# A change to a kernel

A Trainium2 kernel in Tile. Each change is traced through the code before it is run; then its result is given, and at the end why.

## The inputs

The reference program's inputs, by name, type and shape:

~~~text
x: float32 [2, 128, 64, 64]
L0_conv_embed_w: float32 [128, 128]
L0_conv_embed_b: float32 [128]
L0_conv_outc_w: float32 [128, 128]
L0_conv_outc_b: float32 [128]
L0_conv_ln_g: float32 [2, 128]
L0_conv_ln_b: float32 [2, 128]
L0_conv_in_w: float32 [2, 512, 128]
L0_conv_conv_w: float32 [2, 256, 1, 4]
L0_conv_conv_b: float32 [2, 256]
L0_conv_xproj_w: float32 [2, 40, 256]
L0_conv_dtproj_w: float32 [2, 256, 8]
L0_conv_dtproj_b: float32 [2, 256]
L0_conv_A_log: float32 [2, 256, 16]
L0_conv_ssm_D: float32 [2, 256]
L0_conv_mout_w: float32 [2, 128, 256]
L0_conv_ffn_w1: float32 [2, 512, 128]
L0_conv_ffn_b1: float32 [2, 512]
L0_conv_ffn_w2: float32 [2, 128, 512]
L0_conv_ffn_b2: float32 [2, 128]
L1_conv_Wq: float32 [128, 128, 3, 3]
L1_conv_bq: float32 [128]
L1_conv_Wk: float32 [128, 128, 3, 3]
L1_conv_bk: float32 [128]
L1_conv_Wv: float32 [128, 128, 3, 3]
L1_conv_bv: float32 [128]
L1_conv_Wo: float32 [128, 128, 1, 1]
L1_conv_bo: float32 [128]
L2_conv_wq: float32 [128, 128]
L2_conv_bq: float32 [128]
L2_conv_wk: float32 [128, 128]
L2_conv_bk: float32 [128]
L2_conv_wv: float32 [128, 128]
L2_conv_bv: float32 [128]
L2_conv_gamma: float32 [1]
L3_conv_conv_w: float32 [4, 128, 128, 3, 3]
L3_conv_conv_b: float32 [4, 128]
L3_conv_attn_in_w: float32 [384, 128]
L3_conv_attn_in_b: float32 [384]
L3_conv_attn_out_w: float32 [128, 128]
L3_conv_attn_out_b: float32 [128]
L3_conv_ln_g: float32 [128]
L3_conv_ln_b: float32 [128]
L3_conv_fus_w: float32 [128, 512]
L3_conv_fus_b: float32 [128]
~~~

## The kernel

This version passes the check below. Parts that the changes do not touch are left out, as marked.

~~~python
from contextlib import ExitStack
import concourse.bass as bass
from concourse import mybir
from concourse._compat import with_exitstack
F32 = mybir.dt.float32
AF = mybir.ActivationFunctionType
ALU = mybir.AluOpType
AX = mybir.AxisListType
PSUM = bass.MemoryType.PSUM
ACT = mybir.EngineType.Activation
B, C, H, W = 2, 128, 64, 64
N = H * W
P = 128
CH = 512
NCH = N // CH
RPC = CH // W
# ... lines 17 to 26 left out
NS = len(SCALES)
# ... lines 28 to 53 left out
def tile_conv_seq(ctx: ExitStack, tc, x, consts, vecs, wemb, wlay, wconv, wdt, wqkv, wsmall, wms, out):
# ... lines 55 to 58 left out
    xt = kp.tile([P, B, H + 2, W + 2], F32, name="xt")
    nc.sync.dma_start(kc, consts)
    nc.sync.dma_start(vec, vecs)
    def xv(b, c):
        return xt[:, b, 1 + c * RPC : 1 + (c + 1) * RPC, 1 : W + 1]
    def rows(ap):
        return ap.rearrange("p (h w) -> p h w", w=W)
    for b in range(B):
# ... lines 67 to 69 left out
        nc.gpsimd.memset(xt[:, b, 1 : H + 1, W + 1 : W + 2], 0.0)
# ... lines 71 to 80 left out
    def pick(row, k, m=P):
        return ident[:k, row : row + 1].to_broadcast([k, m])
    layers, scans = ctx.enter_context(ExitStack()), ctx.enter_context(ExitStack())
    with tc.manual_schedule(), ExitStack() as s:
        wp = layers.enter_context(tc.tile_pool(name="l0w", bufs=1))
        spl = layers.enter_context(tc.tile_pool(name="l0t", bufs=1))
        mm = layers.enter_context(tc.tile_pool(name="l0mm", bufs=2, space=PSUM))
        yp = layers.enter_context(tc.tile_pool(name="l0y", bufs=1, space=PSUM))
        sp = scans.enter_context(tc.tile_pool(name="l0s", bufs=1, side="right"))
# ... lines 90 to 95 left out
        nc.vector.tensor_reduce(sel, ident.rearrange("p (q m) -> p m q", q=4), AX.X, ALU.add)
        fsel = wp.tile([P, 4, 4, 32], F32, name="fsel")
        for g in range(4):
            nc.vector.tensor_copy(fsel[:, g], ident[:, 32 * g : 32 * g + 32].unsqueeze(1).to_broadcast([P, 4, 32]))
# ... lines 100 to 104 left out
        def load_layer(l):
            cw = sp.tile([P, KC + 1, DI], F32, name="cw", tag="h", bufs=5)
            nc.sync.dma_start(cw[:, KC, :], wlay[l][:, :DI])
            nc.sync.dma_start(cw[:, :KC, :].rearrange("p k d -> p (k d)"), wconv[l : l + 1, :].to_broadcast([P, KC * DI]))
# ... lines 109 to 143 left out
        def fold(which):
            g = [raws[which][:, :, k, :] for k in range(3)]
            lo, hi = (sp.tile([P, 3, 3, C], F32, name=n, tag="h", bufs=5) for n in ("ulo", "uhi"))
            tt, ts, stt = nc.vector.tensor_tensor, nc.vector.tensor_scalar, nc.vector.scalar_tensor_tensor
            tt(lo[:, 1], g[0], g[2], ALU.add)
            ts(lo[:, 1], lo[:, 1], -1.0 / 6, None, ALU.mult)
            stt(lo[:, 0], g[1], 1.0 / 6, lo[:, 1], ALU.mult, ALU.add)
            stt(lo[:, 1], g[1], -1.0 / 6, lo[:, 1], ALU.mult, ALU.add)
            stt(hi[:, 0], g[2], 4.0, g[0], ALU.mult, ALU.add)
            ts(hi[:, 0], hi[:, 0], 1.0 / 24, None, ALU.mult)
            stt(lo[:, 2], g[1], -1.0 / 12, hi[:, 0], ALU.mult, ALU.add)
            stt(hi[:, 0], g[1], 1.0 / 12, hi[:, 0], ALU.mult, ALU.add)
            ts(hi[:, 1], g[0], 0.25, None, ALU.mult)
            nc.vector.tensor_copy(hi[:, 2], g[2])
            for k, u in enumerate((lo, hi)):
                nc.sync.dma_start(ufold[which][:, 9 * k : 9 * k + 9, :], u.rearrange("p s y c -> p (s y) c"))
        items = [(b, l, c) for b in range(B) for l in range(NL) for c in range(NCH)]
        NI, NST, NSL = len(items), 8, 32
        st = [{} for _ in items]
        carries = {}
        prev_xn = [None]
        def has(i):
            return 0 <= i < NI
# ... lines 167 to 171 left out
        def mmt(name, p=P):
            return mm.tile([p, CH], F32, name=name, tag="mm")
        def embed(i):
            if items[i][1] == 0:
                st[i]["pe"] = mmt("pe")
                nc.tensor.matmul(st[i]["pe"], lhsT=we[:, 0, :], rhs=tv(i), start=True, stop=True)
        def embed_out(i):
            if items[i][1] == 0:
                nc.scalar.activation(tv(i), rows(st[i].pop("pe")), AF.Identity, bias=v1("embed_b"))
        def ln_centre(w, k, i):
            pc = w["pc", k] = mmt("pc")
            nc.tensor.matmul(pc, lhsT=cm, rhs=tv(i), start=True, stop=True)
        def ln_square(w, k, i):
            if "sq" not in w:
                w["sq"] = spl.tile([P, 2, CH], F32, name="sq", tag="sq")
                w["cen"] = spl.tile([P, 2, CH], F32, name="cen", tag="cen")
            pc = w.pop(("pc", k))
            nc.scalar.activation(w["sq"][:, k, :], pc, AF.Square)
            nc.scalar.copy(w["cen"][:, k, :], pc)
        def ln_var(w, n):
            var = w["var"] = mmt("var", 2)
# ... lines 193 to 195 left out
        def ln_eps(w, n):
            w["ve"] = spl.tile([2, CH], F32, name="ve", tag="ve")
            nc.scalar.activation(w["ve"][:n], w.pop("var")[:n], AF.Identity, bias=eps[:n])
        def ln_rs(w, n):
            w["rs"] = spl.tile([2, CH], F32, name="rs", tag="rs")
            nc.scalar.activation(w["rs"][:n], w["ve"][:n], AF.Ln)
            nc.scalar.activation(w["rs"][:n], w["rs"][:n], AF.Exp, scale=-0.5)
            w["nt"] = spl.tile([2, CH], F32, name="nt", tag="nt")
            nc.scalar.activation(w["nt"][:n], w["rs"][:n], AF.Square)
        def ln_newton(w, n):
            nt = w["nt"][:n]
            nc.gpsimd.tensor_tensor(nt, nt, w["ve"][:n], ALU.mult)
            nc.scalar.activation(nt, nt, AF.Identity, bias=c15[:n], scale=-0.5)
# ... lines 209 to 211 left out
        def ln_spread(w, k, n):
            w["pr", k] = mmt("pr")
            nc.tensor.matmul(w["pr", k], lhsT=pick(k, n), rhs=w["rs"][:n], start=True, stop=True)
        def ln_scale(w, k, i):
            cen = w["cen"][:, k, :]
            nc.vector.scalar_tensor_tensor(cen, cen, vl("ln_g", i), w.pop(("pr", k)), ALU.mult, ALU.mult)
        def ln_shift(w, k, i, second):
# ... lines 219 to 228 left out
            nc.scalar.activation(dst, w["cen"][:, k, :], AF.Identity, bias=vl("ln_b", i))
        def pu_taps(i, j, ks):
            w = st[i]
            if ks[0] == 0:
                if j == 0:
                    w["u"] = sp.tile([P, NJ, CH], F32, name="u", tag="u", bufs=3)
                w["pu"] = mmt("pu")
# ... lines 236 to 240 left out
        def pu_out(i, j):
            nc.scalar.activation(st[i]["u"][:, j, :], st[i].pop("pu"), AF.Identity, bias=vl("conv_b", i, j))
        def pz_mm(i, j):
# ... lines 244 to 246 left out
            st[i]["pz"] = mmt("pz")
            nc.tensor.matmul(st[i]["pz"], lhsT=wl[items[i][1]][:, at : at + P], rhs=st[i]["xn"][:, KC - 1 :], start=True, stop=True)
        def pz_out(i, j):
            nc.scalar.copy(st[i]["z"][:, j, :], st[i].pop("pz"))
# ... lines 251 to 254 left out
        def xproj(i):
            w = st[i]
            pd = w["pd"] = mmt("pd", NX)
# ... lines 258 to 260 left out
        def xproj_out(i):
            st[i]["dbl"] = sp.tile([NX, CH], F32, name="dbl", tag="dbl")
            nc.scalar.copy(st[i]["dbl"], st[i].pop("pd"))
        def spread_bc(i, k):
# ... lines 265 to 269 left out
            for q in range(4):
                src = dr[k * DS + 4 * q : k * DS + 4 * q + 4, :].rearrange("(o m) f -> o (m f)", o=1)
                nc.sync.dma_start(o[32 * q : 32 * q + 32].rearrange("p m f -> p (m f)"), src.to_broadcast([32, 4 * CH]))
        def dtproj(i, j):
            st[i]["pt", j] = mmt("pt")
            nc.tensor.matmul(st[i]["pt", j], lhsT=wd[items[i][1]][:, j * P : (j + 1) * P], rhs=st[i]["dbl"][:R], start=True, stop=True)
        def soft_plus(i):
            w = st[i]
            w["dt"] = sp.tile([P, NJ, CH], F32, name="dt", tag="dt", bufs=2)
            for j in range(NJ):
                nc.scalar.activation(w["dt"][:, j, :], w.pop(("pt", j)), AF.Softplus, bias=vl("dt_b", i, j))
# ... lines 281 to 295 left out
        def times_b(g):
            i, s_ = divmod(g, NST)
            h = st[i]["h", s_] = sp.tile([P, 4, CH], F32, name="h", tag="h", bufs=5)
            pdu = st[i].pop(("pdu", s_))
            nc.vector.tensor_tensor(h, st[i]["bc", 0], pdu.unsqueeze(1).to_broadcast([P, 4, CH]), ALU.mult)
        def decay(t):
# ... lines 302 to 305 left out
            nc.scalar.activation(da, st[i]["dtb", s_], AF.Exp, scale=am[items[i][1]][:, j, gg, m : m + 1])
        def scan(t):
# ... lines 308 to 314 left out
            h, da = st[i]["h", s_], st[i].pop(("da", s_, m))
            nc.vector.tensor_tensor_scan(h[:, m, :], da, h[:, m, :], carries[b, l][:, j, gg, m : m + 1], ALU.mult, ALU.add)
# ... lines 317 to 323 left out
                st[i]["py", j] = yp.tile([P, CH], F32, name="py", tag="y")
# ... lines 325 to 332 left out
        def y_out(i, j):
            u = st[i]["u"][:, j, :]
            nc.vector.scalar_tensor_tensor(u, u, vl("ssm_D", i, j), st[i].pop(("py", j)), ALU.mult, ALU.add)
        def gate(i):
            nc.gpsimd.tensor_tensor(st[i]["z"], st[i]["z"], st[i]["u"], ALU.mult)
        def mix_out(i):
            po = st[i]["po"] = mmt("po")
            for j in range(NJ):
                at = WL_MO + j * P
                nc.tensor.matmul(po, lhsT=wl[items[i][1]][:, at : at + P], rhs=st[i]["z"][:, j, :], start=(j == 0), stop=False)
            nc.tensor.matmul(po, lhsT=ident, rhs=tv(i), start=False, stop=True)
        def mix_add(i):
            nc.scalar.copy(tv(i), rows(st[i].pop("po")))
        def ffn_up(i, f):
            w = st[i]
            if f == 0:
                if i == NI - 1:
# ... lines 350 to 352 left out
            ph = mmt("ph")
# ... lines 354 to 359 left out
        def ffn_down(i, fs):
            if fs[0] == 0:
                st[i]["pf"] = mmt("pf")
# ... lines 363 to 367 left out
        def ffn_add(i):
# ... lines 369 to 372 left out
            nc.scalar.activation(tv(i), rows(st[i].pop("pf")), AF.Identity, bias=vl("ffn_b2", i))
        def out_mm(i):
            if items[i][1] == NL - 1:
                st[i]["po"] = mmt("po2")
                nc.tensor.matmul(st[i]["po"], lhsT=we[:, 1, :], rhs=tv(i), start=True, stop=False)
                nc.tensor.matmul(st[i]["po"], lhsT=ident, rhs=st[i].pop("xr"), start=False, stop=True)
        def out_add(i):
            if items[i][1] == NL - 1:
                nc.scalar.activation(tv(i), rows(st[i].pop("po")), AF.Identity, bias=v1("outc_b"))
            st[i].clear()
        def background(i):
# ... lines 384 to 391 left out
            if has(p):
                at(7, y_out, p, 1), at(7, gate, p)
                at(9, mix_out, p), at(11, mix_add, p)
# ... lines 395 to 430 left out
        NG, NT = NI * NST, NI * NSL
# ... lines 432 to 448 left out
        for i in range(-2, NI):
# ... lines 450 to 452 left out
        todo = background(NI)
        for t_ in range(8):
            slot(NI, todo, t_)
# ... lines 456 to 460 left out
        QG = 256
        NB, NTH = P // 32, N // P // 2
        NU = 8 * N // QG
        LAG = 14
        spa = s.enter_context(tc.tile_pool(name="ata", bufs=1, reuse_waits="tile", side="right"))
# ... lines 466 to 474 left out
        def load(which, half):
            slot = sta["ring"] = (sta.get("ring", -1) + 1) % 3
            where[which, half] = slot
            nc.sync.dma_start(uw[:, slot], ufold[which][:, 9 * half : 9 * half + 9, :])
        dlo = uw[:, 3].rearrange("p a c -> p (a c)").rearrange("p (s y j) -> p s y j", s=4, j=16)
        def inputs(r, cc):
# ... lines 481 to 483 left out
            def x1(k):
                return xt[:, b, 16 * cc : 16 * cc + 18, k : k + W - 3 : 4]
            tt, stt = nc.vector.tensor_tensor, nc.vector.scalar_tensor_tensor
            return [
                lambda: stt(d[0], x1(1), -4.0, x1(3), ALU.mult, ALU.add),
                lambda: stt(d[1], x1(2), -4.0, x1(4), ALU.mult, ALU.add),
                lambda: tt(d[0], d[1], d[0], ALU.subtract),
                lambda: stt(d[1], d[1], 2.0, d[0], ALU.mult, ALU.subtract),
                lambda: tt(d[2], x1(3), x1(1), ALU.subtract),
                lambda: tt(d[3], x1(4), x1(2), ALU.subtract),
                lambda: stt(d[2], d[2], -2.0, d[3], ALU.mult, ALU.add),
                lambda: stt(d[3], d[3], 2.0, d[2], ALU.mult, ALU.subtract),
                lambda: stt(d[4], x1(2), -5.0, x1(4), ALU.mult, ALU.add),
                lambda: stt(d[4], x1(0), 4.0, d[4], ALU.mult, ALU.add),
                lambda: stt(d[5], x1(3), -5.0, x1(5), ALU.mult, ALU.add),
                lambda: stt(d[5], x1(1), 4.0, d[5], ALU.mult, ALU.add),
# ... lines 500 to 518 left out
        def products(which):
            by = products_by(which)
            while True:
                try:
                    next(by)
                except StopIteration as end:
                    return end.value
        def outputs(pa, pb, dst, bias):
            tt, stt = nc.vector.tensor_tensor, nc.vector.scalar_tensor_tensor
            df = spa.tile([P, 2, QG], F32, name="df", tag="df")
            put(df[:, 0, :], pa[:, 0, :], bias)
            nc.scalar.copy(df[:, 1, :], pa[:, 1, :])
            tt(dst[0], df[:, 0, :], pa[:, 2, :], ALU.add)
            tt(dst[2], df[:, 1, :], pa[:, 3, :], ALU.add)
            tt(df, df, pa[:, 2:4, :], ALU.subtract)
            tt(dst[1], dst[2], pb[:, 0, :], ALU.add)
            stt(dst[2], dst[2], 4.0, dst[0], ALU.mult, ALU.add)
            tt(dst[0], dst[0], dst[1], ALU.add)
            stt(dst[1], df[:, 1, :], 2.0, df[:, 0, :], ALU.mult, ALU.add)
            stt(dst[3], df[:, 1, :], 8.0, df[:, 0, :], ALU.mult, ALU.add)
            tt(dst[3], dst[3], pb[:, 1, :], ALU.add)
        def dense(r, which, at, n, ps):
            w = WS_Q + which * C
            rhs = xt[:, runs[r][1], 1 + at // W : 1 + (at + n) // W, 1 : W + 1]
# ... lines 543 to 561 left out
        def turned(cc):
            for i in range(2):
                pt = psa.tile([P, 4, P], F32, name="pvt", tag="acc")
# ... lines 565 to 604 left out
        def exponentials(r, blk):
            scale = 1.0 if runs[r][0] else float(C) ** -0.5
            nm = spa.tile([P, 1], F32, name="nm", tag="nm", bufs=2)
            nc.vector.tensor_reduce(nm, sta["mx"], AX.X, ALU.max)
            nc.vector.tensor_scalar(nm, nm, -scale, None, ALU.mult)
            sm = sta["sm", r, blk] = spa.tile([P, 2], F32, name="sm", tag="sm", bufs=2)
            for hh in range(2):
                sc = sta["sc", r, blk, hh]
                nc.scalar.activation(sc, sc, AF.Exp, bias=nm, scale=scale, accum_out=sm[:, hh : hh + 1])
        def turn(r, blk, hh):
            grp, it = divmod(blk, 2)
            if hh == 0:
# ... lines 617 to 619 left out
                nc.vector.tensor_reduce(rec, sta.pop(("sm", r, blk)), AX.X, ALU.add)
                nc.vector.reciprocal(rec, rec)
            if it == 0:
                sta["pt", r, grp, hh] = sp.tile([P, QG // 32, NTH, 32], F32, name="pt", tag="pt", bufs=4)
            pt = sta["pt", r, grp, hh]
            tr = spa.tile([P, NB, NTH, 32], F32, name="tr", tag="tr", bufs=2)
            nc.vector.transpose(tr, sta.pop(("sc", r, blk, hh)).rearrange("p (t r f) -> p r t f", r=NB, f=32))
# ... lines 627 to 637 left out
        def product(r, u):
            grp, w = divmod(u, 8)
            if w == 0:
                sta["po", r, grp] = psa.tile([P, QG], F32, name="po", tag="acc")
# ... lines 642 to 654 left out
        def xg(r, grp):
            l, b = runs[r]
            if l:
                k = QG // W
                return xt[:, b, 1 + grp * k : 1 + (grp + 1) * k, 1 : W + 1]
            cc, i = divmod(grp, 4)
            return xt[:, b, 1 + 16 * cc : 17 + 16 * cc, 1 + i : W + 1 : 4]
        def divide(r, grp):
            on = sta["on", r, grp] = sp.tile([P, QG], F32, name="on", tag="on")
            nc.vector.tensor_tensor(on, sta.pop(("po", r, grp)), sta.pop(("rb", r, grp)), ALU.mult)
            if runs[r][0]:
                nc.vector.scalar_tensor_tensor(xg(r, grp), rows(on), v1("gamma"), xg(r, grp), ALU.mult, ALU.add)
# ... lines 667 to 670 left out
        def finish(r, grp):
            if not runs[r][0]:
                nc.vector.scalar_tensor_tensor(xg(r, grp), sta.pop(("p2", r, grp)).rearrange("p (h w) -> p h w", w=16), v1("bo1"), xg(r, grp), ALU.add, ALU.add)
# ... lines 674 to 681 left out
        def beginning():
            for which, half in ((0, LO), (0, HI), (1, LO)):
                load(which, half)
# ... lines 685 to 711 left out
        for k in range(8, 2 * NSL):
            if k == NSL:
                todo = background(NI + 1)
            for _ in range(int(beside[k - 8]) if k - 8 < len(beside) else 0):
                next(steps, None)
            slot(NI + k // NSL, todo, k % NSL)
# ... lines 718 to 721 left out
        sp = s.enter_context(tc.tile_pool(name="ats", bufs=1, reuse_waits="tile"))
# ... lines 723 to 768 left out
                elif u == LAG:
                    load(0, LO), load(0, HI)
                    if r == 0:
                        load(1, LO)
            if w == 7:
                in_turn(lambda r, u: finish_mm(r, u // 8), LAG + 9)
            in_turn(product, LAG)
            if w == 7:
                in_turn(lambda r, u: finish(r, u // 8), LAG + 9)
            if w in (3, 7):
                in_turn(lambda r, u: exponentials(r, u // 4), 3)
            if w in (1, 5):
                in_turn(lambda r, u: turn(r, u // 4, 0), 5)
            if w in (3, 7):
                in_turn(lambda r, u: turn(r, u // 4, 1), 7)
            if w == 2:
                in_turn(lambda r, u: diagonals(r, u // 8), 10)
            if w == 3:
                in_turn(lambda r, u: spread(r, u // 8), 11)
            if w == 5:
                in_turn(lambda r, u: divide(r, u // 8), LAG + 7)
            if now < NCC:
                turned(now)
            if r and now < NALL and u == LAG - 1:
                values(r)
    with ExitStack() as s, tc.manual_schedule():
        sp = s.enter_context(tc.tile_pool(name="mss", bufs=1, reuse_waits="tile"))
        mm = s.enter_context(tc.tile_pool(name="msmm", bufs=3, reuse_waits="tile", space=PSUM))
        pac = s.enter_context(tc.tile_pool(name="mspa", bufs=1, reuse_waits="tile", space=PSUM))
        pwp = s.enter_context(tc.tile_pool(name="mspw", bufs=1, reuse_waits="tile", space=PSUM))
        ws = sp.tile([P, NWS - NWA], F32, name="ws")
        nc.sync.dma_start(ws, wsmall[:, NWA:])
        spread = sp.tile([P, NS, P], F32, name="spread")
        spr = sp.tile([P, NS, NH], F32, name="spr")
        nc.vector.tensor_reduce(spr, ident.rearrange("p (s h t) -> p t h s", s=NS, h=NH), AX.X, ALU.add)
        for ti in range(NS):
            src = spr[:, ti, :].unsqueeze(2).to_broadcast([P, NH, HD])
            nc.vector.tensor_copy(spread[:, ti, :].rearrange("p (h d) -> p h d", h=NH), src)
        mean = sp.tile([P, 32], F32, name="mean")
        nc.vector.tensor_scalar(mean, ones[:, :32], 1.0 / P, None, ALU.mult)
        wout = ws[:, WS_OUT : WS_OUT + C]
        wt = sp.tile([P, C], F32, name="wt")
        wc = sp.tile([P, C], F32, name="wc")
        pt = mm.tile([P, CH], F32, name="pwt", tag="mm")
        nc.tensor.transpose(pt[:, :C], wout, ident)
        nc.scalar.copy(wt, pt[:, :C])
        pt = mm.tile([P, CH], F32, name="pwc", tag="mm")
        nc.tensor.matmul(pt[:, :C], lhsT=wt, rhs=cm, start=True, stop=True)
        nc.scalar.copy(wc, pt[:, :C])
        bcen = sp.tile([P, 1], F32, name="bcen")
        pt = mm.tile([P, CH], F32, name="pbc", tag="mm")
        nc.tensor.matmul(pt[:, :1], lhsT=cm, rhs=v1("attn_out_b"), start=True, stop=True)
        nc.scalar.copy(bcen, pt[:, :1])
        wfus = sp.tile([P, NS, C], F32, name="wfus")
        wf = ws[:, WS_FUS : WS_FUS + NS * C].rearrange("p (s c) -> p s c", s=NS)
        nc.vector.tensor_scalar(wfus, wf, v1("ln_g3"), None, ALU.mult)
        bfus = sp.tile([P, 1], F32, name="bfus")
        pt = mm.tile([P, CH], F32, name="pbf", tag="mm")
        for si in range(NS):
            nc.tensor.matmul(pt[:, :1], lhsT=wf[:, si, :], rhs=v1("ln_b3"), start=(si == 0), stop=(si == NS - 1))
        nc.vector.tensor_tensor(bfus, pt[:, :1], v1("fus_b"), ALU.add)
        eps = sp.tile([P, 1], F32, name="eps")
        nc.gpsimd.memset(eps, LN_EPS)
        c15 = sp.tile([P, 1], F32, name="c15")
        nc.gpsimd.memset(c15, 1.5)
        b4 = sp.tile([P, 1], F32, name="b4")
        nc.vector.tensor_scalar(b4, v1("conv_b3", 1), 0.25, None, ALU.mult)
        wgt = {}
        for si in (2, 3):
            wgt[si] = sp.tile([P, SCALES[si]], F32, name=f"wgt{si}")
            for k in range(SCALES[si]):
                w = (k + 0.5) / SCALES[si] - 0.5
                nc.gpsimd.memset(wgt[si][:, k : k + 1], w if w > 0 else w + 1.0)
        items = [(b, c) for b in range(B) for c in range(NCH)]
        NI = len(items)
        st = [{} for _ in items]
        low = {}
        coarse = {}
        def has(i):
            return 0 <= i < NI
# ... lines 849 to 854 stand in the diff
                hh = H // sc_
# ... lines 856 to 866 stand in the diff
            if r0 == 0:
                coarse["fl", si] = sp.tile([P, hh, hh], F32, name=f"fl_{si}", tag=f"fl{si}")
            rn = min(hh, CH // hh)
            pcv = mmt("pcs")[:, : rn * hh]
            xs = coarse["xs", si]
            for tap in range(9):
                dy, dx = divmod(tap, 3)
                nc.tensor.matmul(
                    pcv, lhsT=wm[:, si, tap, :], rhs=xs[:, r0 + dy : r0 + dy + rn, dx : dx + hh], start=(tap == 0), stop=(tap == 8)
                )
            dst = coarse["fl", si][:, r0 : r0 + rn, :]
            src = pcv.rearrange("p (h w) -> p h w", w=hh)
            if si == 1:
# ... lines 880 to 906 stand in the diff
            if not taps:
                return
            if taps[0] == 0:
                st[i]["pf"] = mmt("pf")
            for tap in taps:
                dy, dx = divmod(tap, 3)
                rhs = xt[:, b, c * RPC + dy : (c + 1) * RPC + dy, dx : dx + W]
                nc.tensor.matmul(st[i]["pf"], lhsT=wm[:, 0, tap, :], rhs=rhs, start=(tap == 0), stop=(tap == 8))
        def conv_out(i):
            nc.scalar.activation(st[i]["f"][:, 0, :], st[i].pop("pf"), AF.Identity, bias=v1("conv_b3", 0))
        def features(i):
            b, c = items[i]
            f = st[i]["f"] = sp.tile([P, NS, CH], F32, name="f", tag="f", bufs=3)
            fv, (lo, _) = rows(f[:, 1, :]), low[1]
            for k in range(2):
                far = 4 * c + 2 * k
                nc.gpsimd.tensor_scalar(fv[:, k::2, :], lo[:, 4 * c + 1 : 4 * c + 5, :], 3.0, None, ALU.mult)
                nc.gpsimd.tensor_tensor(fv[:, k::2, :], fv[:, k::2, :], lo[:, far : far + 4, :], ALU.add)
            for si in (2, 3):
                n, h = RPC // SCALES[si], SCALES[si] // 2
                shape = [P, n, h, W]
                fv, (lo, di) = f[:, si, :].rearrange("p (n k w) -> p n k w", n=n, w=W), low[si]
                for k in range(2):
                    half, r = fv[:, :, k * h : (k + 1) * h, :], n * c + k
                    w = wgt[si][:, k * h : (k + 1) * h].unsqueeze(1).unsqueeze(3).to_broadcast(shape)
                    nc.gpsimd.tensor_tensor(half, di[:, r : r + n, :].unsqueeze(2).to_broadcast(shape), w, ALU.mult)
                    nc.gpsimd.tensor_tensor(half, half, lo[:, r : r + n, :].unsqueeze(2).to_broadcast(shape), ALU.add)
        def project(i, m, si):
            pq = mmt("pqkv")
            at = WS_IN + m * C
            nc.tensor.matmul(pq, lhsT=ws[:, at : at + C], rhs=st[i]["f"][:, si, :], start=True, stop=True)
            if m == 1:
                st[i]["k", si] = pq
                return
            name = "qkv"[m]
            if m == 2:
                v = st[i]["v", si] = sp.tile([P, CH], F32, name="v", tag="v", bufs=5)
                nc.scalar.activation(v, pq, AF.Identity, bias=v1("attn_in_b", m))
                return
            if si == 0:
                st[i][name] = sp.tile([P, NS, CH], F32, name=name, tag=name)
            nc.scalar.activation(st[i][name][:, si, :], pq, AF.Identity, bias=v1("attn_in_b", m))
        def product(i, ti):
            pr = st[i]["prod", ti] = sp.tile([P, NS, CH], F32, name="prod", tag="prod", bufs=6)
            k = st[i].pop(("k", ti)).unsqueeze(1).to_broadcast([P, NS, CH])
            nc.vector.scalar_tensor_tensor(pr, k, v1("attn_in_b", 1), st[i]["q"], ALU.add, ALU.mult)
        def scores(i, ti):
            if ti == 0:
                st[i]["psc"] = pac.tile([P, CH], F32, name="psc", tag="acc")
            pr, at = st[i].pop(("prod", ti)), K_HS + P - ti
            for si in range(NS):
                nc.tensor.matmul(
                    st[i]["psc"][32 * si : 32 * si + 32, :], lhsT=kc[:, at : at + 32], rhs=pr[:, si, :],
                    start=(ti == 0), stop=(ti == NS - 1), tile_position=(0, 32 * si),
                )
        G4 = CH // NS
        def soft_max(i):
            tt = st[i]["tt"] = sp.tile([P, CH], F32, name="tt", tag="tt")
            nc.vector.transpose(tt, st[i].pop("psc"))
            tv = tt.rearrange("p (g t) -> p g t", t=NS)
            mx = sp.tile([P, G4], F32, name="mx4", tag="sm4")
            nc.vector.tensor_reduce(mx, tv, AX.X, ALU.max)
            nc.vector.tensor_tensor(tv, tv, mx.unsqueeze(2).to_broadcast([P, G4, NS]), ALU.subtract)
        def soft_exp(i):
            tt = st[i]["tt"]
            nc.scalar.activation(tt, tt, AF.Exp, scale=float(HD) ** -0.5)
        def soft_sum(i):
            tt = st[i].pop("tt")
            tv = tt.rearrange("p (g t) -> p g t", t=NS)
            sm = sp.tile([P, G4], F32, name="sm4", tag="sm4")
            nc.vector.tensor_reduce(sm, tv, AX.X, ALU.add)
            nc.vector.reciprocal(sm, sm)
            nc.vector.tensor_tensor(tv, tv, sm.unsqueeze(2).to_broadcast([P, G4, NS]), ALU.mult)
            st[i]["at"] = sp.tile([P, CH], F32, name="at", tag="at")
            nc.vector.transpose(st[i]["at"], tt)
        def weights(i, ti):
            pw = st[i]["pw"] = pwp.tile([P, NS, CH], F32, name="pw", tag="pw")
            for si in range(NS):
                r = slice(32 * si, 32 * si + 32)
                nc.tensor.matmul(
                    pw[:, si, :], lhsT=spread[r, ti, :], rhs=st[i]["at"][r, :], start=True, stop=True, tile_position=(32 * si, 0)
                )
        def weighted(i, ti):
            o = st[i]["ov", ti] = sp.tile([P, NS, CH], F32, name="ov", tag="prod", bufs=6)
            v = st[i].pop(("v", ti)).unsqueeze(1).to_broadcast([P, NS, CH])
            nc.vector.tensor_tensor(o, v, st[i].pop("pw"), ALU.mult)
        def add_ov(eng, i, a, b):
            o = st[i]["ov", a]
            eng.tensor_tensor(o, o, st[i].pop(("ov", b)), ALU.add)
        def mix_out(i, si):
            w = st[i]
            if si == 0:
                w["cen"] = sp.tile([P, NS, CH], F32, name="cen", tag="cen")
                w["sq"] = sp.tile([P, NS, CH], F32, name="sq", tag="prod", bufs=6)
            po = mmt("po")
            nc.tensor.matmul(po, lhsT=cm, rhs=w["f"][:, si, :], start=True, stop=False)
            nc.tensor.matmul(po, lhsT=wc, rhs=w["ov", 0][:, si, :], start=False, stop=True)
            nc.scalar.activation(w["sq"][:, si, :], po, AF.Square, bias=bcen)
            nc.scalar.activation(w["cen"][:, si, :], po, AF.Identity, bias=bcen)
        def variance(i):
            w = st[i]
            pva = w["pva"] = pac.tile([P, CH], F32, name="pva", tag="acc")
            for si in range(NS):
                nc.tensor.matmul(
                    pva[32 * si : 32 * si + 32, :], lhsT=mean, rhs=w["sq"][:, si, :], start=True, stop=True,
                    tile_position=(0, 32 * si),
                )
            rs = w["rs"] = sp.tile([P, CH], F32, name="rs", tag="rs")
            nc.scalar.activation(rs, pva, AF.Ln, bias=eps)
            nc.scalar.activation(rs, rs, AF.Exp, scale=-0.5)
            w["nt"] = sp.tile([P, CH], F32, name="nt", tag="tt")
            nc.scalar.activation(w["nt"], rs, AF.Square)
        def newton(i):
            w = st[i]
            nc.vector.scalar_tensor_tensor(w["nt"], w.pop("pva"), LN_EPS, w["nt"], ALU.add, ALU.mult)
            nc.scalar.activation(w["nt"], w["nt"], AF.Identity, bias=c15, scale=-0.5)
            nc.vector.tensor_tensor(w["rs"], w["rs"], w["nt"], ALU.mult)
        def factors(i):
            w = st[i]
            prs = w["prs"] = pwp.tile([P, NS, CH], F32, name="prs", tag="pw")
            for si in range(NS):
                r = slice(32 * si, 32 * si + 32)
                nc.tensor.matmul(
                    prs[:, si, :], lhsT=ident[r, 32 * si : 32 * si + 1].to_broadcast([32, P]), rhs=w["rs"][r, :],
                    start=True, stop=True, tile_position=(32 * si, 0),
                )
        def normalise(i):
            w = st[i]
            nc.vector.tensor_tensor(w["cen"], w["cen"], w.pop("prs"), ALU.mult)
        def fuse(i, sis):
            w = st[i]
            if sis[0] == 0:
                w["pfus"] = pac.tile([P, CH], F32, name="pfus", tag="acc")
            for si in sis:
                nc.tensor.matmul(w["pfus"], lhsT=wfus[:, si, :], rhs=w["cen"][:, si, :], start=(si == 0), stop=(si == NS - 1))
            if sis[-1] < NS - 1:
                return
            b, c = items[i]
            ot = sp.tile([P, CH], F32, name="ot", tag="ot")
            nc.scalar.activation(ot, w["pfus"], AF.Identity, bias=bfus)
            nc.sync.dma_start(out[b, :, c * RPC : (c + 1) * RPC, :].rearrange("c h w -> c (h w)"), ot)
            w.clear()
        def period(n, extra):
            o, p, m, r = n - 1, n, n + 1, n + 2
            def do(i, f, *a):
                if has(i):
                    f(i, *a)
            def more(k):
                for f, a in extra.get((n, k), ()):
                    f(*a)
            do(r, features)
            do(r, conv, (0, 1))
            for ti in range(NS):
                do(m, product, ti)
                if ti == 0:
                    do(o, normalise)
                do(p, weights, ti)
                if ti + 2 < NS:
                    do(m, project, 1, ti + 2)
                if ti > 0:
                    do(m, scores, ti - 1)
                do(p, weighted, ti)
                if ti == 1 and has(p):
                    add_ov(nc.gpsimd, p, 0, 1)
                if ti == 0:
                    do(o, fuse, range(NS))
                do(r, conv, ((), (2, 3), (4, 5), (6, 7))[ti])
                more(ti)
            do(m, scores, NS - 1)
            if has(p):
                add_ov(nc.vector, p, 2, 3)
                add_ov(nc.vector, p, 0, 2)
            do(m, soft_max)
            do(r, conv, (8,))
            do(r, conv_out)
            for si in range(NS):
                do(m, project, 2, si)
            do(m, soft_exp)
            do(m, soft_sum)
            more(4)
            for si in range(NS):
                do(p, mix_out, si)
            more(5)
            do(p, variance)
            for si in range(NS):
                if si == 2:
# ... lines 1093 to 1116 stand in the diff
        a = a.reshape(-1, P, *a.shape[1:])
        return np.moveaxis(a, 1, 0).reshape(P, -1)
    f = {k[8:] if k.startswith("L0_conv_") else k: np.asarray(v) for k, v in i.items()}
    v = {"embed_b": f["embed_b"], "outc_b": f["outc_b"]}
    for l in range(NL):
        for name, key in (
            ("ln_g", "ln_g"), ("ln_b", "ln_b"), ("conv_b", "conv_b"), ("dt_b", "dtproj_b"), ("ssm_D", "ssm_D"),
            ("ffn_b1", "ffn_b1"), ("ffn_b2", "ffn_b2"), ("A_log", "A_log"),
        ):
            v[f"{name}{l}"] = f[key][l]
    for n in "qkvo":
        v[f"b{n}1"] = f[f"L1_conv_b{n}"]
    for n in "qkv":
        v[f"b{n}2"] = f[f"L2_conv_b{n}"]
    v["gamma"] = np.broadcast_to(f["L2_conv_gamma"], (P,))
    v["conv_b3"] = f["L3_conv_conv_b"].reshape(-1)
    for n in ("attn_in_b", "attn_out_b", "fus_b"):
        v[n] = f["L3_conv_" + n]
    v["ln_g3"], v["ln_b3"] = f["L3_conv_ln_g"], f["L3_conv_ln_b"]
    wlay = np.stack([
        np.concatenate([
            f["in_w"][l].T, cols(f["xproj_w"][l].T), cols(f["mout_w"][l].T), f["ffn_w1"][l].T, cols(f["ffn_w2"][l].T),
        ], axis=1)
        for l in range(NL)
    ])
    wsmall = [f["L1_conv_Wo"][:, :, 0, 0].T] + [f[f"L2_conv_w{n}"].T for n in "qkv"]
    wsmall += [f["L3_conv_attn_in_w"].T, f["L3_conv_attn_out_w"].T, cols(f["L3_conv_fus_w"].T)]
    consts = np.zeros((P, NK), np.float32)
    ch = np.arange(P)
    consts[ch, K_ID + ch] = 1.0
    consts[:, K_CM : K_CM + P] = np.eye(P) - 1.0 / P
    consts[ch, K_HS + P + 4 * (ch // HD)] = 1.0
    consts[:, K_VS + 8] = 1.0 / P
    consts[:, K_ONE : K_ONE + P] = 1.0
    return {
        "x": f["x"],
        "consts": consts,
        "vecs": np.concatenate([cols(v[n]) for n, _ in _VEC], axis=1),
        "wemb": np.stack([f["embed_w"].T, f["outc_w"].T], axis=1),
        "wlay": wlay,
        "wconv": f["conv_w"][:, :, 0, :].transpose(0, 2, 1).reshape(NL, KC * DI),
        "wdt": f["dtproj_w"].transpose(0, 2, 1),
        "wqkv": np.stack([f[f"L1_conv_W{n}"].transpose(1, 2, 3, 0).reshape(C, 9, C) for n in "qkv"], axis=1),
        "wsmall": np.concatenate(wsmall, axis=1),
        "wms": f["L3_conv_conv_w"].transpose(2, 0, 3, 4, 1).reshape(C, NS, 9, C),
    }
_ORDER = ["x", "consts", "vecs", "wemb", "wlay", "wconv", "wdt", "wqkv", "wsmall", "wms"]
def kernel(**inputs):
    import numpy as np
    import concourse.bacc as bacc
    import concourse.tile as tile
    from concourse.bass_utils import run_bass_kernel_spmd as run
    nc = bacc.Bacc("TRN2", target_bir_lowering=False, num_devices=1)
    laid = _layout(inputs)
    arrays, args = {}, []
    for name in _ORDER:
        a = np.ascontiguousarray(laid[name])
        arrays[f"in_{name}"] = a
        args.append(nc.dram_tensor(f"in_{name}", a.shape, mybir.dt.from_np(a.dtype), kind="ExternalInput").ap())
    args.append(nc.dram_tensor("out_0", (B, C, H, W), F32, kind="ExternalOutput").ap())
    with tile.TileContext(nc) as tc:
        tile_conv_seq(tc, *args)
    r = run(nc, [arrays], core_ids=[0])
    return r.results[0]["out_0"]
~~~

## The check

Each version is built for the chip and then run in the instruction-level simulator with its race detector on. The run must end, and the outputs must be finite and agree with the reference within bounds. A version can fail by a data race, a semaphore race, a deadlock, NaN or inf, wrong values, a read of memory that it has not written, or a refusal by the build. The simulator fills memory that was never written with NaN and refuses most reads of bytes that still belong to an earlier tile. Tile gives a tile its slot at its first write; tiles of one tag take their slots in the order in which the code first writes them, while other ready work may be reordered; a deadlock over slots is found when the kernel is built.

## Change 1, to the kernel above

~~~diff
--- before.py
+++ after.py
@@ -849,6 +849,7 @@
         def mmt(name):
             return mm.tile([P, CH], F32, name=name, tag="mm")
         def means(b):
+            eng = nc.gpsimd if b else nc.vector
             prev, off = xt[:, b], 1
             for si in range(1, NS):
                 sc_ = SCALES[si]
@@ -856,11 +857,14 @@
                 t1 = sp.tile([P, 2 * hh, hh], F32, name=f"t1_{si}", tag="prod", bufs=6)
                 sm = sp.tile([P, hh, hh], F32, name=f"sm_{si}", tag=f"fl{si}")
                 e = off + 2 * hh
-                nc.vector.tensor_tensor(t1, prev[:, off:e, off:e:2], prev[:, off:e, off + 1 : e : 2], ALU.add)
-                nc.vector.tensor_tensor(sm, t1[:, 0 : 2 * hh : 2, :], t1[:, 1 : 2 * hh : 2, :], ALU.add)
+                eng.tensor_tensor(t1, prev[:, off:e, off:e:2], prev[:, off:e, off + 1 : e : 2], ALU.add)
+                eng.tensor_tensor(sm, t1[:, 0 : 2 * hh : 2, :], t1[:, 1 : 2 * hh : 2, :], ALU.add)
                 xs = coarse["xs", si] = sp.tile([P, hh + 2, hh + 2], F32, name=f"xs_{si}", tag=f"xs{si}")
                 nc.gpsimd.memset(xs, 0.0)
-                nc.scalar.activation(xs[:, 1 : hh + 1, 1 : hh + 1], sm, AF.Copy, scale=1.0 / (sc_ * sc_))
+                if b:
+                    nc.gpsimd.tensor_scalar(xs[:, 1 : hh + 1, 1 : hh + 1], sm, 1.0 / (sc_ * sc_), None, ALU.mult)
+                else:
+                    nc.scalar.activation(xs[:, 1 : hh + 1, 1 : hh + 1], sm, AF.Copy, scale=1.0 / (sc_ * sc_))
                 prev, off = sm, 0
         def coarse_conv(si, r0):
             hh = H // SCALES[si]
@@ -880,27 +884,34 @@
                 nc.scalar.activation(dst, src, AF.Identity, bias=b4, scale=0.25)
             else:
                 nc.scalar.activation(dst, src, AF.Identity, bias=v1("conv_b3", si))
-        def columns(si):
+        def columns(b, si, part):
+            eng = nc.gpsimd if b else nc.vector
             sc_ = SCALES[si]
             hh, half = H // sc_, sc_ // 2
             fl = coarse["fl", si]
-            df = sp.tile([P, hh, hh - 1], F32, name=f"df_{si}", tag="prod", bufs=6)
-            nc.vector.tensor_tensor(df, fl[:, :, 1:], fl[:, :, : hh - 1], ALU.subtract)
-            lo = sp.tile([P, hh + 2, W], F32, name=f"lo_{si}", tag=f"lo{si}")
-            mid = lo[:, 1 : hh + 1, :]
-            nc.vector.tensor_copy(mid[:, :, :half], fl[:, :, 0:1].to_broadcast([P, hh, half]))
-            nc.vector.tensor_copy(mid[:, :, W - half :], fl[:, :, hh - 1 : hh].to_broadcast([P, hh, half]))
-            for kk in range(half, half + sc_):
-                end = kk + sc_ * (hh - 2) + 1
-                nc.vector.scalar_tensor_tensor(
-                    mid[:, :, kk:end:sc_], df, (kk + 0.5) / sc_ - 0.5, fl[:, :, : hh - 1], ALU.mult, ALU.add
-                )
-            nc.vector.tensor_copy(lo[:, 0, :], lo[:, 1, :])
-            nc.vector.tensor_copy(lo[:, hh + 1, :], lo[:, hh, :])
+            if part == 0:
+                df = coarse["df", si] = sp.tile([P, hh, hh - 1], F32, name=f"df_{si}", tag="prod", bufs=6)
+                eng.tensor_tensor(df, fl[:, :, 1:], fl[:, :, : hh - 1], ALU.subtract)
+                lo = coarse["lo", si] = sp.tile([P, hh + 2, W], F32, name=f"lo_{si}", tag=f"lo{si}")
+                mid = lo[:, 1 : hh + 1, :]
+                eng.tensor_copy(mid[:, :, :half], fl[:, :, 0:1].to_broadcast([P, hh, half]))
+                eng.tensor_copy(mid[:, :, W - half :], fl[:, :, hh - 1 : hh].to_broadcast([P, hh, half]))
+                return
+            lo = coarse["lo", si]
+            if part == 1:
+                mid, df = lo[:, 1 : hh + 1, :], coarse.pop(("df", si))
+                for kk in range(half, half + sc_):
+                    end = kk + sc_ * (hh - 2) + 1
+                    nc.vector.scalar_tensor_tensor(
+                        mid[:, :, kk:end:sc_], df, (kk + 0.5) / sc_ - 0.5, fl[:, :, : hh - 1], ALU.mult, ALU.add
+                    )
+                return
+            eng.tensor_copy(lo[:, 0, :], lo[:, 1, :])
+            eng.tensor_copy(lo[:, hh + 1, :], lo[:, hh, :])
             di = None
             if si > 1:
                 di = sp.tile([P, hh + 1, W], F32, name=f"di_{si}", tag=f"di{si}")
-                nc.vector.tensor_tensor(di, lo[:, 1:, :], lo[:, : hh + 1, :], ALU.subtract)
+                eng.tensor_tensor(di, lo[:, 1:, :], lo[:, : hh + 1, :], ALU.subtract)
             low[si] = lo, di
         def conv(i, taps):
             b, c = items[i]
@@ -1093,24 +1104,52 @@
                     do(p, newton)
                 do(r, project, 0, si)
             do(r, project, 1, 0)
-            do(p, factors)
+            if p != NI - 2:
+                do(p, factors)
             do(r, project, 1, 1)
             more(6)
+        def ending():
+            o, p = NI - 2, NI - 1
+            for ti in range(NS):
+                weights(p, ti)
+                weighted(p, ti)
+                if ti == 1:
+                    add_ov(nc.gpsimd, p, 0, 1)
+            factors(o)
+            normalise(o)
+            fuse(o, range(NS))
+            add_ov(nc.vector, p, 2, 3)
+            a, b = st[p]["ov", 0], st[p].pop(("ov", 2))
+            for si in range(NS):
+                nc.vector.tensor_tensor(a[:, si, :], a[:, si, :], b[:, si, :], ALU.add)
+            for si in range(NS):
+                mix_out(p, si)
+            variance(p)
+            newton(p)
+            factors(p)
+            w = st[p]
+            for si in range(NS):
+                nc.vector.tensor_tensor(w["cen"][:, si, :], w["cen"][:, si, :], w["prs"][:, si, :], ALU.mult)
+                fuse(p, (si,))
         means(0)
         for r0 in (0, 16):
             coarse_conv(1, r0)
         coarse_conv(2, 0), coarse_conv(3, 0)
         for si in range(1, NS):
-            columns(si)
+            for part in range(3):
+                columns(0, si, part)
         last = NCH - 3
         extra = {
             (last - 3, 4): [(means, (1,))],
             (last - 2, 1): [(coarse_conv, (1, 0))], (last - 2, 3): [(coarse_conv, (1, 16))],
             (last - 1, 1): [(coarse_conv, (2, 0))], (last - 1, 3): [(coarse_conv, (3, 0))],
-            (last, 4): [(columns, (si,)) for si in range(1, NS)],
+            (last, 3): [(columns, (1, si, 0)) for si in range(1, NS)],
+            (last, 4): [(columns, (1, si, 1)) for si in range(1, NS)],
+            (last, 5): [(columns, (1, si, 2)) for si in range(1, NS)],
         }
-        for n in range(-2, NI + 1):
+        for n in range(-2, NI - 1):
             period(n, extra)
+        ending()
 def _layout(i):
     import numpy as np
     def cols(a):
~~~

### Trace

**Step 1. The hunks.**
- `means`: `eng` is GpSimd for `b=1`. It touches xt, t1 (tag `prod`, 6 slots), sm (tag `fl{si}`) and xs. The scaling moves from ScalarE to GpSimd for `b=1`.
- `columns(b, si, part)`: three parts. df (tag `prod`) and lo (tag `lo{si}`) now live across calls. Parts 0 and 2 are on GpSimd for `b=1`, part 1 on VectorE.
- `period`: `factors` is skipped when `p == NI - 2`.
- `ending()`: the last drain, touching `pw`, `acc`, `mm`, `cen`, `prod`, `rs` and `tt`.
- Schedule: columns are spread over (last, 3), (last, 4) and (last, 5). The loop stops at n = NI-2.

**Step 2. Operands of `means(1)`.** GpSimd has no path to PSUM. Is any operand there? xt, t1, sm and xs all come from SBUF pools (`sp.tile`, `kp.tile`). For si=1, off=1, hh=32 and e=65, so `prev[:, 1:65, 1:65:2]` is [P,64,32], equal to t1. The next scales use off=0: e=32 gives [32,16], and e=16 gives [16,8]. xs receives `sm` times 1/(sc²), the same factor as before. `nc.gpsimd.memset(xs, 0.0)` precedes the interior write, and Tile adds the order between them. No operand crosses partitions, so each Q7 core reads what it wrote itself.

**Step 3. Slots of `means(1)`.** It runs at (last-3, 4), so n=2 (last = 8-3 = 5). The `prod` tiles live in code order are ov0 and one t1 at a time, under 6. sm takes `fl{si}`, whose batch-0 contents were last read by `columns(0, ...)` before the loop. fl of batch 1 follows at n=3 and n=4 and waits for sm's readers, which are GpSimd operations with no later dependency. That closes.

**Step 4. Coverage and names in `columns`.** For si=1: hh=32, half=1. Part 0 writes mid columns 0 and 63. Part 1 has kk=1 and 2, with end = kk+61: columns 1,3,…,61 and 2,4,…,62. All 64 are written. For si=3, with scale 8 as the shapes suggest, half=4 and hh=8: columns 0–3 and 60–63 in part 0, then kk=4..11 in steps of 8 with 7 values each, covering 4–59. Part 2 copies rows 1 and hh into rows 0 and hh+1, then forms di. `coarse["df", si]` is set in part 0 and popped in part 1. `coarse["lo", si]` is still there in part 2. `low[si]` is rebound only in part 2. For batch 0, the three parts run in sequence for each si, giving the old operations.

**Step 5. Is lo overwritten while batch 0 still needs it?** Part 0 now comes at (5, 3). `do(r, features)` at the head of period 5 has r=7, the last batch-0 item. features(8) is at period 6, after part 2 at (5, 5). The lo slot waits for features(7), which stands earlier on the same GpSimd queue and needs nothing from later code. lo is not overwritten too early.

**Step 6. Three df tiles at once in `prod`.** At ti=3 of period 5, `product(m, 3)` has taken a tile; `scores(m, 2)` releases product 2; `weighted(p, 3)` takes ov3. Live: ov0 (ov1 was added in and popped at ti=1), ov2, ov3 and prod3, which is four. Then `(last, 3): [(columns, (1, si, 0)) ...]` takes df1, df2 and df3: seven tiles for six slots. Does df3 deadlock?

df3's first write is a GpSimd subtraction. The next releases in code are prod3, by `do(m, scores, NS - 1)` on TensorE, and ov3, by `add_ov(nc.vector, p, 2, 3)`. scores needs psc, taken at ti=0, and prod3, already written by VectorE. Ahead of it on TensorE are only weights(p, 3) and conv taps (6, 7); neither needs df3. The add needs ov2 and ov3. It does not need the GpSimd queue beyond df2, and `add_ov(nc.gpsimd, p, 0, 1)` was queued at ti=1, ahead of the columns. So df3 waits for a release on another engine, and that release waits for nothing of df3. No later `prod` tile has to be first written before that release: the next is sq in `mix_out`.

**Step 7. Does the builder accept a wait on later code?** The unchanged part has such a case: at (last-2, 1), after product 1, tag `mm` holds k2, k3 and pf in three slots, and `coarse_conv(1, 0)` asks for pcs. Its release comes from `product(m, 2)`, later in code on VectorE. That is a count of the same form, resolved by other ready work proceeding. The stated slot rule gives the same for df3. Part 1 on VectorE waits for df3, but both the releasing add and product 3 stand before it in the VectorE queue. No cycle is found.

**Step 8. The skipped factors.** The last period is n=14 (NI=16), with o=13, p=14, m=15. It does normalise and fuse(13), mix_out, variance and newton(14), and through soft_sum(15). `factors(14)` is skipped. Had it run, prs would have held the only `pw` slot while ending's weights asked for it. Ending has o=14, p=15, and calls factors(14) after four weights/weighted pairs. rs(14) is intact, since tag `rs` is next taken by variance(15), later.

**Step 9. `ending` by tags.**
- `pw`: four pw tiles, each read by weighted, then prs(14), read by normalise, then prs(15).
- `cen`: cen(14) is finished by fuse(14) before mix_out(15) takes it.
- `acc`: psc(15) was read by soft_max and pva(14) by newton; then come pfus(14), pva(15) and pfus(15), each drained before the next.
- `tt`: tt(15) is read by soft_sum, then nt(14), then nt(15).
- `prod`: at most four ov tiles, then sq.

v(15,0..3), at(15) and f(15) were written in earlier periods. Nothing here wants a slot held by later code on the same queue.

**Step 10. Values in `ending`.** ov0 += ov1 is on GpSimd, ov2 += ov3 on VectorE. `a, b = st[p]["ov", 0], st[p].pop(("ov", 2))` keeps ov0 for mix_out, and the per-si adds cover all four slices. `fuse(p, (si,))` allocates pfus at si=0, with start at 0 and stop at 3. It returns early for 0..2; at 3 it writes out and clears. `w["prs"]` is read before the clear in that trip. st[14] is cleared separately.

**Step 11. PSUM.** A matmul with start clears bits over its bank and quadrants, by the Trainium skill's PSUM page. The pfus(15) group stays open while VectorE reads prs. No other start enters the `acc` bank, because prs occupies the four `pw` banks and factors(15) ended before. The four row tiles of factors write `prs[:, si, :]`, one 2 KiB bank each, so no two row tiles share a bank. Tile orders VectorE's reads of prs after those matmuls.

**Step 12. Weighing.** No tile shape or slot count grows, and every new GpSimd operand is in SBUF. The riskiest access is df3's first write, seventh of six in code order; it is closed by `do(m, scores, NS - 1)`, which frees prod3 independently of GpSimd. The residual risk is that the builder treats that wait differently under its manual schedule. The forecast is a pass, with a slot deadlock as the alternative.

Verdict before the run: it passes the check (chance of passing: 86 in 100).

### Result

The version passed the check. It also gave the right result on a Trainium2 chip.

## Why change 1 passed

A near version deadlocked:

~~~text
DeadlockException: Deadlock detected!
Tile cen_26809 (needed by I-26815, InstActivation from kernel.py::1016) is waiting for a slot of tag 'cen' (without tag= or offset=, a tile's tag is its name) of pool 'mss' (bufs=1); all of that tag's slots are held by cen_26734.
Tile po_26826 (needed by I-26827, InstMatmult from kernel.py::1013) is waiting for a slot of tag 'mm' of pool 'msmm' (bufs=3); all of that tag's slots are held by po_26811, po_26816, po_26821.
If the tiles on a line above must be live at the same time, raise bufs= for their tag or give some of them another tag.
  line 1217, in kernel: with tile.TileContext(nc) as tc:
~~~

From that version to this one:

~~~diff
--- before.py
+++ after.py
@@ -1048,5 +1048,5 @@
             w = st[i]
             if sis[0] == 0:
-                w["pfus"] = mmt("pfus") if i == NI - 2 else pac.tile([P, CH], F32, name="pfus", tag="acc")
+                w["pfus"] = pac.tile([P, CH], F32, name="pfus", tag="acc")
             for si in sis:
                 nc.tensor.matmul(w["pfus"], lhsT=wfus[:, si, :], rhs=w["cen"][:, si, :], start=(si == 0), stop=(si == NS - 1))
@@ -1117,14 +1117,13 @@
                     add_ov(nc.gpsimd, p, 0, 1)
             factors(o)
+            normalise(o)
+            fuse(o, range(NS))
             add_ov(nc.vector, p, 2, 3)
             a, b = st[p]["ov", 0], st[p].pop(("ov", 2))
             for si in range(NS):
                 nc.vector.tensor_tensor(a[:, si, :], a[:, si, :], b[:, si, :], ALU.add)
-            normalise(o)
             for si in range(NS):
                 mix_out(p, si)
-            fuse(o, (0, 1))
             variance(p)
-            fuse(o, (2, 3))
             newton(p)
             factors(p)
~~~

The easiest place to break was `ending()`, where item 15's last stages start while item 14 still owns the only `cen` slot. `fuse(o, range(NS))` stands before `mix_out(p, si)`, so the last matmul reading cen(14) is ahead of every `po` matmul on TensorE's queue. `normalise(o)`, its VectorE input, comes before the per-slice adds.

In the near version all four `mix_out` calls preceded `fuse(o, (0, 1))`, and `fuse(o, (2, 3))` came after `variance(p)`. The message shows the result. The activation that would write cen_26809 waits for cen_26734, evidently item 14's. The three `mm` slots hold po_26811, po_26816 and po_26821, and po_26826 waits for one of them. Each `po` is freed only by activations that end in the write of `cen`. The matmuls that would release cen_26734 stand behind the blocked `po` matmul on TensorE, so the cycle closes.

The rule is a bufs=1 tag whose last reader must not be queued behind work that waits for the next tile of that tag. It follows from the code, the slot rule and the message; the Trainium skill's TensorE page adds that matmuls stay in program order. The build found the deadlock, so the near version gave no program. The passing version ran correctly on the chip too.

The trace in hindsight. The forecast was right. Step 9 decided it: "cen(14) is finished by fuse(14) before mix_out(15) takes it". Step 12 ranked df3's first write as riskiest instead; the near run failed at `cen`.

Step 6, "Ahead of it on TensorE are only weights(p, 3) and conv taps (6, 7)": false, since `do(m, scores, ti - 1)` also puts scores(m, 2) there. Step 6, "psc, taken at ti=0": in the period's loop, by which that step counts, scores(m, 0) is called at ti=1. Both leave its conclusion standing.

The count of seven df, ov and prod tiles for six slots holds, and the build's acceptance settles the doubt in steps 7 and 12. Steps 2 and 4 take their sizes from SCALES, which is left out.

To carry over. When a hand-ordered pipeline drain interleaves two items, check for each bufs=1 tag that the old tile's last reader precedes, on its in-order engine, all work that needs slots freed only after the new tile's first write.
